# A change to a kernel

A Trainium2 kernel in Tile. Each change is traced through the code before it is run; then its result is given, and at the end why.

## The inputs

From the reference program:

~~~python
kernel_name = 'mk_cond_seq_d2_seqx_r4_d7c5d6'
~~~

The reference program's inputs, by name, type and shape:

~~~text
x: float32 [64, 64, 512]
itok_B_17_1546: int32 [64]
itok_B_1_2: int32 [64]
_lenS: int32 [64]
L0_cond_Wq: float32 [512, 512]
L0_cond_Wk: float32 [512, 512]
L0_cond_Wv: float32 [512, 512]
L0_cond_Wp: float32 [512, 512]
L0_cond_bp: float32 [512]
L0_cond_cW1: float32 [512, 2048]
L0_cond_cb1: float32 [2048]
L0_cond_cW2: float32 [2048, 512]
L0_cond_cb2: float32 [512]
L0_cond_mW1: float32 [1024, 2048]
L0_cond_mb1: float32 [2048]
L0_cond_mW2: float32 [2048, 512]
L0_cond_mb2: float32 [512]
L1_cond_W_down: float32 [3, 512, 256]
L1_cond_b_down: float32 [3, 256]
L1_cond_W_up: float32 [3, 256, 512]
L1_cond_b_up: float32 [3, 512]
L1_cond_gamma: float32 [3, 512]
L1_cond_beta: float32 [3, 512]
~~~

## The kernel

This version passes the check below.

~~~python
from contextlib import ExitStack
import concourse.bass as bass
import concourse.tile as tile
from concourse import mybir
from concourse.bass import ds, ts
from concourse.masks import make_identity
from concourse._compat import with_exitstack
F32 = mybir.dt.float32
F32R = mybir.dt.float32r
I32 = mybir.dt.int32
AF = mybir.ActivationFunctionType
ALU = mybir.AluOpType
AX = mybir.AxisListType
PSUM = bass.MemoryType.PSUM
DRAM = bass.MemoryType.DRAM
P = 128
B, T, V = 64, 64, 512
H = 2048
NTOK = B * T
NB = 512
NBLK = NTOK // NB
BPB = NB // T
C = V // P
R, KD = 3, 256
NQ = NTOK // P
OOB = 8192
LN_EPS = 1e-5
NSLOT = 43
LAG = 2
@with_exitstack
def rec_kernel(ctx: ExitStack, tc: tile.TileContext, a: dict, out: bass.AP):
    nc = tc.nc
    xf = a["x"].rearrange("b t v -> (b t) v")
    outf = out.rearrange("b t v -> (b t) v")
    sc = V ** -0.5
    const = ctx.enter_context(tc.tile_pool(name="const", bufs=1))
    pool = ctx.enter_context(tc.tile_pool(name="slots", bufs=NSLOT))
    op = ctx.enter_context(tc.tile_pool(name="op", bufs=1))
    dram = ctx.enter_context(tc.tile_pool(name="dram", bufs=1, space=DRAM))
    acc = ctx.enter_context(tc.tile_pool(name="acc", bufs=1, space=PSUM))
    rot = ctx.enter_context(tc.tile_pool(name="rot", bufs=4, space=PSUM))
    uid = [0]
    def nm(s):
        uid[0] += 1
        return f"{s}{uid[0]}"
    def ptile():
        return rot.tile([P, NB], F32, tag="rot", name=nm("rot"))
    def acctile(m):
        return acc.tile([P, NB], F32, tag=f"acc{m}", name=nm(f"acc{m}_"))
    def slot(dt=F32R):
        return pool.tile([P, 2, NB], dt, tag="slot", name=nm("slot"))
    def otile():
        return op.tile([P, NB], F32, tag="o", bufs=4, name=nm("o"))
    def rtile():
        return op.tile([P, NB], F32, tag="raw", bufs=4, name=nm("raw"))
    def gtile():
        return op.tile([P, NB], F32, tag="g32", bufs=2, name=nm("g32"))
    def f(ap):
        return ap.bitcast(F32)
    def mm3(ps, wH, wL, xH, xL, start, stop):
        nc.tensor.matmul(ps, wH, xH, start=start, stop=False)
        nc.tensor.matmul(ps, wH, xL, start=False, stop=False)
        nc.tensor.matmul(ps, wL, xH, start=False, stop=stop)
    def split_psum(t, ps):
        nc.scalar.copy(t[:, 0, :], ps)
        nc.vector.tensor_tensor(t[:, 1, :], ps, f(t[:, 0, :]), ALU.subtract)
    def split_sbuf(t, src):
        nc.vector.tensor_copy(t[:, 0, :], src)
        nc.vector.tensor_tensor(t[:, 1, :], src, f(t[:, 0, :]), ALU.subtract)
    def load_split(src, k=1):
        r = rtile()
        nc.sync.dma_start(r.rearrange("p (k h) -> p k h", k=k), src)
        t = slot()
        split_sbuf(t, r)
        return t
    ident = const.tile([P, P], F32, name="ident")
    make_identity(nc, ident)
    xT_d = [[dram.tile([P, 2, NB], F32, name=f"xT_d{n}_{h}") for h in range(2)] for n in range(NBLK)]
    attn_d = [[dram.tile([P, 2, NB], F32, name=f"attn_d{n}_{h}") for h in range(2)] for n in range(NBLK)]
    cms_d = [[dram.tile([P, NB], F32, name=f"cms_d{n}_{c}") for c in range(C)] for n in range(NBLK)]
    part_d = [[dram.tile([P, NB], F32, name=f"part_d{n}_{c}") for c in range(C)] for n in range(NBLK)]
    x1_d = dram.tile([NBLK, P, C, NB], F32, name="x1_d")
    def load_rows(W):
        res = []
        for h in range(2):
            t = slot(F32)
            nc.sync.dma_start(t, W[h * 2 * P : (h + 1) * 2 * P, :].rearrange("(c p) v -> p c v", p=P))
            res.append(t)
        return res
    raw_w = {w: load_rows(a["L0_cond_" + w]) for w in ("Wq", "Wk", "Wv")}
    wp_raw = load_rows(a["L0_cond_Wp"])
    nbp, ncb1, ncb2, nmb1, nmb2 = 0, 4, 20, 24, 40
    biasT = const.tile([P, 44], F32, name="biasT")
    bdT = const.tile([P, R * 2], F32, name="bdT")
    onehotT = const.tile([P, C, B], F32, name="onehotT")
    sidx = const.tile([P, NQ], I32, name="sidx")
    gidx = const.tile([P, NQ], I32, name="gidx")
    fidx = const.tile([P, R, 4], I32, name="fidx")
    bdsel = const.tile([P, 2, NBLK], F32, name="bdsel")
    rolei = const.tile([1, NBLK], I32, name="rolei")
    fblk = const.tile([1, R], I32, name="fblk")
    with tc.tile_pool(name="tab", bufs=1) as tab:
        def iota(shape, pattern, base=0, cm=0):
            ti = tab.tile(shape, I32, name=nm("ii"))
            nc.gpsimd.iota(ti, pattern, base=base, channel_multiplier=cm)
            tf = tab.tile(shape, F32, name=nm("if"))
            nc.vector.tensor_copy(tf, ti)
            return tf
        rl_i = tab.tile([B, 1], I32, name="rl_i")
        nc.scalar.dma_start(rl_i, a["itok_B_1_2"].rearrange("(b o) -> b o", o=1))
        code_i = tab.tile([B, 1], I32, name="code_i")
        nc.scalar.dma_start(code_i, a["itok_B_17_1546"].rearrange("(b o) -> b o", o=1))
        brow = tab.tile([44, P], F32, name="brow")
        for off, n, key in ((nbp, 4, "bp"), (ncb1, 16, "cb1"), (ncb2, 4, "cb2"), (nmb1, 16, "mb1"), (nmb2, 4, "mb2")):
            nc.scalar.dma_start(brow[off : off + n, :], a["L0_cond_" + key].rearrange("(c p) -> c p", p=P))
        bdrow = tab.tile([R * 2, P], F32, name="bdrow")
        nc.scalar.dma_start(bdrow, a["L1_cond_b_down"].rearrange("r (c p) -> (r c) p", p=P))
        rl = tab.tile([B, 1], F32, name="rl")
        nc.vector.tensor_copy(rl, rl_i)
        neg = tab.tile([B, 1], F32, name="neg")
        nc.vector.tensor_scalar(neg, rl, 0.0, float(R), ALU.is_lt, ALU.mult)
        rw = tab.tile([B, 1], F32, name="rw")
        nc.vector.tensor_tensor(rw, rl, neg, ALU.add)
        rc = tab.tile([B, 1], F32, name="rc")
        nc.vector.tensor_scalar(rc, rw, 0.0, float(R - 1), ALU.max, ALU.min)
        r3 = iota([B, R], [[1, R]])
        roh = tab.tile([B, R], F32, name="roh")
        nc.vector.tensor_scalar(roh, r3, rc, None, ALU.is_equal)
        ones = tab.tile([B, P], F32, name="ones")
        nc.vector.memset(ones, 1.0)
        before = tab.tile([B, B], F32, name="before")
        nc.vector.memset(before, 1.0)
        nc.gpsimd.affine_select(
            out=before, in_=before, compare_op=ALU.is_gt, fill=0.0, base=0, pattern=[[1, B]], channel_multiplier=-1
        )
        ps_c = ptile()
        nc.tensor.matmul(ps_c[:, :R], ones, roh, start=True, stop=True)
        ps_r = ptile()
        nc.tensor.matmul(ps_r[:B, :R], before, roh, start=True, stop=True)
        st = tab.tile([P, R], F32, name="st")
        nc.vector.memset(st, 0.0)
        nc.vector.tensor_copy(st[:, 1:2], ps_c[:, 0:1])
        nc.vector.tensor_tensor(st[:, 2:3], ps_c[:, 1:2], st[:, 1:2], ALU.add)
        pos3 = tab.tile([B, R], F32, name="pos3")
        nc.vector.tensor_tensor(pos3, ps_r[:B, :R], st[:B, :], ALU.add)
        posm = tab.tile([B, R], F32, name="posm")
        nc.vector.tensor_tensor(posm, pos3, roh, ALU.mult)
        pos = tab.tile([B, 1], F32, name="pos")
        nc.vector.reduce_sum(pos, posm, axis=AX.X)
        sf = iota([B, B], [[1, B]])
        M = tab.tile([B, B], F32, name="M")
        nc.vector.tensor_scalar(M, sf, pos, None, ALU.is_equal)
        row_f = iota([B, P], [[0, 2], [1, T]], cm=T)
        lo = tab.tile([B, 2, P], F32, name="lo")
        nc.vector.memset(lo, 0.0)
        nc.vector.tensor_copy(lo[:, 0, :T], row_f[:, :T])
        nc.vector.tensor_copy(lo[:, 1, T:], row_f[:, T:])
        Mv = M.rearrange("b (q e) -> b e q", e=2)
        ps = ptile()
        nc.tensor.matmul(ps[:, :NQ], lo[:, 0, :], Mv[:, 0, :], start=True, stop=False)
        nc.tensor.matmul(ps[:, :NQ], lo[:, 1, :], Mv[:, 1, :], start=False, stop=True)
        rows = tab.tile([P, NQ], F32, name="rows")
        nc.vector.tensor_copy(rows, ps[:, :NQ])
        nc.vector.tensor_copy(gidx, rows)
        ps = ptile()
        nc.tensor.transpose(ps[:, :44], brow, ident[:44, :44])
        nc.vector.tensor_copy(biasT, ps[:, :44])
        ps = ptile()
        nc.tensor.transpose(ps[:, : R * 2], bdrow, ident[: R * 2, : R * 2])
        nc.vector.tensor_copy(bdT, ps[:, : R * 2])
        b8 = iota([P, NBLK], [[BPB, NBLK]])
        ge1 = tab.tile([P, NBLK], F32, name="ge1")
        nc.vector.tensor_scalar(ge1, b8, st[:, 1:2], None, ALU.is_ge)
        brole = tab.tile([P, NBLK], F32, name="brole")
        nc.vector.scalar_tensor_tensor(brole, b8, st[:, 2:3], ge1, ALU.is_ge, ALU.add)
        nc.vector.tensor_copy(rolei, brole[:1, :])
        beq = tab.tile([P, R, NBLK], F32, name="beq")
        for r in range(R):
            nc.vector.tensor_scalar(beq[:, r, :], brole, float(r), None, ALU.is_equal)
        for k in range(2):
            nc.vector.tensor_scalar(bdsel[:, k, :], beq[:, 0, :], bdT[:, k : k + 1], None, ALU.mult)
            for r in range(1, R):
                nc.vector.scalar_tensor_tensor(
                    bdsel[:, k, :], beq[:, r, :], bdT[:, 2 * r + k : 2 * r + k + 1], bdsel[:, k, :], ALU.mult, ALU.add
                )
        s_i = tab.tile([P, NQ], I32, name="s_i")
        nc.gpsimd.iota(s_i[:T, :], [[2, NQ]], base=0, channel_multiplier=0)
        nc.gpsimd.iota(s_i[T:, :], [[2, NQ]], base=1, channel_multiplier=0)
        spos = tab.tile([P, NQ], F32, name="spos")
        nc.vector.tensor_copy(spos, s_i)
        pg1 = tab.tile([P, NQ], F32, name="pg1")
        nc.vector.tensor_scalar(pg1, spos, st[:, 1:2], None, ALU.is_ge)
        prole = tab.tile([P, NQ], F32, name="prole")
        nc.vector.scalar_tensor_tensor(prole, spos, st[:, 2:3], pg1, ALU.is_ge, ALU.add)
        ok = tab.tile([P, NQ], F32, name="ok")
        nc.vector.tensor_tensor(
            ok.rearrange("p (n t) -> p n t", t=4),
            prole.rearrange("p (n t) -> p n t", t=4),
            brole.unsqueeze(2).broadcast_to([P, NBLK, 4]),
            ALU.is_equal,
        )
        far = tab.tile([P, NQ], F32, name="far")
        nc.vector.tensor_scalar(far, rows, float(OOB), None, ALU.add)
        nc.vector.scalar_tensor_tensor(sidx, ok, -float(OOB), far, ALU.mult, ALU.add)
        fb_i = tab.tile([P, R], I32, name="fb_i")
        nc.vector.tensor_copy(fb_i, st)
        fb_s = tab.tile([P, R], I32, name="fb_s")
        nc.vector.tensor_scalar(fb_s, fb_i, 3, None, ALU.arith_shift_right)
        fb = tab.tile([P, R], F32, name="fb")
        nc.vector.tensor_copy(fb, fb_s)
        fbc = tab.tile([P, R], F32, name="fbc")
        nc.vector.tensor_scalar(fbc, fb, float(NBLK - 1), None, ALU.min)
        nc.vector.tensor_copy(fblk, fbc[:1, :])
        b1 = iota([P, NBLK], [[1, NBLK]])
        nok = tab.tile([P, NQ], F32, name="nok")
        nc.vector.tensor_scalar(nok, ok, -1.0, 1.0, ALU.mult, ALU.add)
        for r in range(1, R):
            mine = tab.tile([P, NQ], F32, name=nm("mine"))
            nc.vector.scalar_tensor_tensor(mine, prole, float(r), nok, ALU.is_equal, ALU.mult)
            fr = tab.tile([P, NQ], F32, name=nm("fr"))
            nc.vector.scalar_tensor_tensor(fr, mine, -float(OOB), far, ALU.mult, ALU.add)
            bs = tab.tile([P, NBLK], F32, name=nm("bs"))
            nc.vector.tensor_scalar(bs, b1, fbc[:, r : r + 1], None, ALU.is_equal)
            fs = tab.tile([P, NBLK, 4], F32, name=nm("fs"))
            nc.vector.tensor_tensor(
                fs, fr.rearrange("p (n t) -> p n t", t=4), bs.unsqueeze(2).broadcast_to([P, NBLK, 4]), ALU.mult
            )
            fx = tab.tile([P, 4], F32, name=nm("fx"))
            nc.vector.reduce_sum(fx, fs.rearrange("p n t -> p t n"), axis=AX.X)
            nc.vector.tensor_copy(fidx[:, r, :], fx)
        code = tab.tile([B, 1], F32, name="code")
        nc.vector.tensor_copy(code, code_i)
        cm = tab.tile([B, B], F32, name="cm")
        nc.vector.tensor_scalar(cm, M, code, None, ALU.mult)
        ps = ptile()
        nc.tensor.matmul(ps[:, :B], ones, cm, start=True, stop=True)
        codes = tab.tile([P, B], F32, name="codes")
        nc.vector.tensor_copy(codes, ps[:, :B])
        pidx = iota([P, C], [[P, C]], cm=1)
        for c in range(C):
            nc.vector.tensor_scalar(onehotT[:, c, :], codes, pidx[:, c : c + 1], None, ALU.is_equal)
    st0 = ExitStack()
    s0 = st0.enter_context(tc.tile_pool(name="s0", bufs=1, reuse_waits="tile"))
    def transposed(w):
        res = []
        for cd in range(C):
            ps = ptile()
            for ci in range(C):
                nc.tensor.transpose(ps[:, ts(ci, P)], raw_w[w][ci // 2][:, ci % 2, ts(cd, P)], ident)
            t = slot()
            split_psum(t, ps)
            res.append(t)
        return res
    def fold(lT, rr):
        res = []
        for ci in range(C):
            ps = acctile(ci)
            for cd in range(C):
                mm3(ps, lT[cd][:, 0, ts(ci, P)], lT[cd][:, 1, ts(ci, P)], rr[cd][:, 0, :], rr[cd][:, 1, :], cd == 0, cd == C - 1)
            t = slot()
            split_psum(t, ps)
            res.append(t)
        return res
    wqT = transposed("Wq")
    wkT = transposed("Wk")
    A = fold(wqT, wkT)
    wvT = transposed("Wv")
    wp = []
    for cd in range(C):
        t = slot()
        split_sbuf(t, wp_raw[cd // 2][:, cd % 2, :])
        wp.append(t)
    WVP = fold(wvT, wp)
    pbd = []
    for i in range(2):
        t = s0.tile([P, 4, P], F32, name=f"pbd{i}")
        nc.vector.memset(t, 0.0)
        pbd.append(t)
    S = {}
    def st_load(n):
        xn = [slot(F32) for _ in range(2)]
        for t in range(4):
            nc.gpsimd.indirect_dma_start(
                out=xn[t // 2][:, t % 2, :],
                out_offset=None,
                in_=xf,
                in_offset=bass.IndirectOffsetOnAxis(ap=gidx[:, 4 * n + t : 4 * n + t + 1], axis=0),
            )
        S[n] = {"xn": xn}
    def st_T(n):
        d = S[n]
        d["x32"], d["xs"] = [], []
        for c in range(C):
            if c % 2 == 0:
                d["x32"].append(slot(F32))
            ps = ptile()
            for t in range(4):
                nc.tensor.transpose(ps[:, ts(t, P)], d["xn"][t // 2][:, t % 2, ts(c, P)], ident)
            x32 = d["x32"][c // 2][:, c % 2, :]
            nc.scalar.copy(x32, ps)
            xs = slot()
            split_sbuf(xs, x32)
            d["xs"].append(xs)
            if c % 2:
                nc.sync.dma_start(xT_d[n][c // 2], d["x32"][c // 2])
    def st_Q(n):
        d = S[n]
        d["t32"] = []
        for j in range(C):
            if j % 2 == 0:
                d["t32"].append(slot(F32))
            ps = acctile(j)
            for k in range(C):
                mm3(ps, A[k][:, 0, ts(j, P)], A[k][:, 1, ts(j, P)], d["xs"][k][:, 0, :], d["xs"][k][:, 1, :], k == 0, k == C - 1)
            nc.scalar.copy(d["t32"][j // 2][:, j % 2, :], ps)
    def st_S(n):
        d = S[n]
        ps = ptile()
        for t in range(4):
            for k in range(C):
                nc.tensor.matmul(
                    ps[:, ts(t, P)],
                    d["t32"][k // 2][:, k % 2, ts(t, P)],
                    d["x32"][k // 2][:, k % 2, ts(t, P)],
                    start=k == 0,
                    stop=k == C - 1,
                )
        mx = s0.tile([P, 4], F32, tag="mx", bufs=2, name=nm("mx"))
        e = s0.tile([P, 4, T], F32, tag="e", bufs=2, name=nm("e"))
        psv = ps.rearrange("p (t q) -> p t q", q=P)
        for h in range(2):
            hp = slice(h * T, (h + 1) * T)
            nc.vector.reduce_max(mx[hp, :], psv[hp, :, hp], axis=AX.X)
        for h in range(2):
            hp = slice(h * T, (h + 1) * T)
            nc.vector.tensor_tensor(
                e[hp], psv[hp, :, hp], mx[hp, :].unsqueeze(2).broadcast_to([T, 4, T]), ALU.subtract
            )
        nc.scalar.activation(e, e, AF.Exp, scale=sc)
        sm = s0.tile([P, 4], F32, tag="sm", bufs=2, name=nm("sm"))
        nc.vector.reduce_sum(sm, e, axis=AX.X)
        rs = s0.tile([P, 4], F32, tag="rs", bufs=2, name=nm("rs"))
        nc.vector.reciprocal(rs, sm)
        for h in range(2):
            hp = slice(h * T, (h + 1) * T)
            nc.vector.tensor_tensor(
                pbd[n % 2][hp, :, hp], e[hp], rs[hp, :].unsqueeze(2).broadcast_to([T, 4, T]), ALU.mult
            )
    def st_PA(n):
        d = S[n]
        ps = ptile()
        for t in range(4):
            nc.tensor.transpose(ps[:, ts(t, P)], pbd[n % 2][:, t, :], ident)
        pT = gtile()
        nc.vector.tensor_copy(pT, ps)
        d["as"] = []
        for c in range(C):
            ps = ptile()
            for t in range(4):
                nc.tensor.matmul(ps[:, ts(t, P)], d["xn"][t // 2][:, t % 2, ts(c, P)], pT[:, ts(t, P)], start=True, stop=True)
            as_ = slot()
            split_psum(as_, ps)
            d["as"].append(as_)
    def st_O(n):
        d = S.pop(n)
        for j in range(C):
            ps = acctile(j)
            for k in range(C):
                mm3(ps, WVP[k][:, 0, ts(j, P)], WVP[k][:, 1, ts(j, P)], d["as"][k][:, 0, :], d["as"][k][:, 1, :], k == 0, k == C - 1)
            o = otile()
            nc.scalar.activation(o, ps, AF.Identity, bias=biasT[:, nbp + j : nbp + j + 1])
            nc.sync.dma_start(attn_d[n][j // 2][:, j % 2, :], o)
    def load_w1(W, k0, j):
        return load_split(W[k0 * P : (k0 + C) * P, ts(j, P)].rearrange("(k p) h -> p k h", p=P), C)
    def load_w2(W, j):
        return load_split(W[ts(j, P), :].unsqueeze(1))
    def load_chunk(st, j):
        W1, W2, nk = st["W"]
        st["w1"][j] = [load_w1(W1, k, j) for k in range(0, nk, C)]
        st["w2"][j] = load_w2(W2, j)
    cW1, cW2 = a["L0_cond_cW1"], a["L0_cond_cW2"]
    mW1, mW2 = a["L0_cond_mW1"], a["L0_cond_mW2"]
    def half(d, n, c):
        return d[n][c // 2][:, c % 2, :]
    def ins_cms(n):
        return [half(attn_d, n, c) for c in range(C)]
    def ins_mod(n):
        return ins_cms(n) + cms_d[n]
    Wd, Wu = a["L1_cond_W_down"], a["L1_cond_W_up"]
    def new_item(n, role=None):
        it = dict(n=n, role=role, x=[], xs=[], h={}, wd=[], wu=[], bc={})
        if role is None:
            it["bd"] = [bdsel[:, k, n : n + 1] for k in range(2)]
            it["idx"] = [sidx[:, 4 * n + q : 4 * n + q + 1] for q in range(4)]
        else:
            it["bd"] = [bdT[:, 2 * role + k : 2 * role + k + 1] for k in range(2)]
            it["idx"] = [fidx[:, role, q : q + 1] for q in range(4)]
        return it
    def role_slice(it):
        if it["role"] is not None:
            return slice(it["role"], it["role"] + 1)
        return ds(nc.sync.value_load(rolei[:1, it["n"] : it["n"] + 1], min_val=0, max_val=R - 1), 1)
    def l1_wdown(it):
        r = role_slice(it)
        for s in range(2):
            src = Wd[r, s * 2 * P : (s + 1) * 2 * P, :].rearrange("o (c p) k -> p (o c) k", p=P)
            it["wd"].append(load_split(src, 2))
    def l1_wup(it):
        r = role_slice(it)
        for s in range(2):
            it["wu"].append(load_split(Wu[r, ts(s, P), :].rearrange("o p v -> p o v")))
        for key in ("b_up", "gamma", "beta"):
            t = late.tile([P, V], F32, tag=key, name=nm(key))
            nc.sync.dma_start(t, a["L1_cond_" + key][r, :].broadcast_to([P, V]))
            it["bc"][key] = t
    def l1_fetch(it):
        nb = ds(nc.sync.value_load(fblk[:1, it["role"] : it["role"] + 1], min_val=0, max_val=NBLK - 1), 1)
        for c in range(C):
            o = otile()
            nc.sync.dma_start(o, x1_d[nb, :, c, :].rearrange("o p t -> p (o t)"))
            t = slot()
            split_sbuf(t, o)
            it["x"].append(o)
            it["xs"].append(t)
    def l1_down(it, k):
        ps = ptile()
        for c in range(C):
            w = it["wd"][c // 2]
            o = (c % 2) * KD + k * P
            mm3(ps, w[:, 0, o : o + P], w[:, 1, o : o + P], it["xs"][c][:, 0, :], it["xs"][c][:, 1, :], c == 0, c == C - 1)
        g32 = gtile()
        nc.scalar.activation(g32, ps, AF.Gelu, bias=it["bd"][k])
        t = slot()
        split_sbuf(t, g32)
        it["h"][k] = t
    def l1_up(it, q):
        pt = ptile()
        for c in range(C):
            nc.tensor.transpose(pt[:, ts(c, P)], it["x"][c][:, ts(q, P)], ident)
        y = late.tile([P, V], F32, tag="y", bufs=2, name=nm("y"))
        nc.vector.tensor_tensor(y, pt, it["bc"]["b_up"], ALU.add)
        ps = ptile()
        for k in range(2):
            w, h = it["wu"][k], it["h"][k]
            mm3(ps, h[:, 0, ts(q, P)], h[:, 1, ts(q, P)], w[:, 0, :], w[:, 1, :], k == 0, k == 1)
        nc.vector.tensor_tensor(y, ps, y, ALU.add)
        small = lambda s, w=1, dt=F32: late.tile([P, w], dt, tag=s, bufs=2, name=nm(s))
        stt = small("stt", 6)
        nc.vector.bn_stats(stt, y)
        mv = small("mv", 2)
        nc.vector.bn_aggr(mv, stt)
        ve = small("ve")
        nc.vector.tensor_scalar(ve, mv[:, 1:2], LN_EPS, None, ALU.add)
        hv = small("hv")
        nc.vector.tensor_scalar(hv, ve, -0.5, None, ALU.mult)
        bits = small("bits")
        nc.vector.tensor_copy(bits, ve.bitcast(I32))
        ri = small("ri", 1, I32)
        nc.vector.tensor_scalar(ri, bits, -0.5, 1597463007.0, ALU.mult, ALU.add)
        r = ri.bitcast(F32)
        for _ in range(4):
            sq = small("sq")
            nc.vector.tensor_tensor(sq, r, r, ALU.mult)
            sv = small("sv")
            nc.vector.tensor_tensor(sv, sq, hv, ALU.mult)
            rn = small("rn")
            nc.vector.scalar_tensor_tensor(rn, sv, 1.5, r, ALU.add, ALU.mult)
            r = rn
        nc.vector.scalar_tensor_tensor(y, y, mv[:, 0:1], it["bc"]["gamma"], ALU.subtract, ALU.mult)
        nc.vector.scalar_tensor_tensor(y, y, r, it["bc"]["beta"], ALU.mult, ALU.add)
        nc.gpsimd.indirect_dma_start(
            out=outf,
            out_offset=bass.IndirectOffsetOnAxis(ap=it["idx"][q], axis=0),
            in_=y,
            in_offset=None,
            bounds_check=NTOK - 1,
            oob_is_err=False,
        )
    def epi_cms(n, m, ps):
        o = otile()
        nc.vector.scalar_tensor_tensor(
            o.rearrange("p (b t) -> p b t", t=T),
            ps.rearrange("p (b t) -> p b t", t=T),
            biasT[:, ncb2 + m : ncb2 + m + 1],
            onehotT[:, m, n * BPB : (n + 1) * BPB].unsqueeze(2).broadcast_to([P, BPB, T]),
            ALU.add,
            ALU.add,
        )
        nc.sync.dma_start(cms_d[n][m], o)
    def epi_2a(n, m, ps):
        o = otile()
        nc.sync.dma_start(o, cms_d[n][m])
        x = otile()
        nc.sync.dma_start(x, half(xT_d, n, m))
        nc.vector.scalar_tensor_tensor(o, ps, biasT[:, nmb2 + m : nmb2 + m + 1], o, ALU.add, ALU.add)
        nc.vector.tensor_tensor(o, o, x, ALU.add)
        nc.sync.dma_start(part_d[n][m], o)
    parts = {}
    items = [new_item(n) for n in range(NBLK)]
    def fetch_parts(n):
        parts[n] = []
        for m in range(C):
            o = otile()
            nc.sync.dma_start(o, part_d[n][m])
            parts[n].append(o)
    def epi_2b(n, m, ps):
        o = parts[n][m]
        nc.vector.tensor_tensor(o, ps, o, ALU.add)
        nc.vector.tensor_scalar(o, o, 0.0, 1.0, ALU.max, ALU.min)
        nc.sync.dma_start(x1_d[n, :, m, :], o)
        t = slot()
        split_sbuf(t, o)
        items[n]["x"].append(o)
        items[n]["xs"].append(t)
    pend = []
    def l2(item):
        st, n, j, g, accs, first, last = item
        w2 = st["w2"][j]
        for m in range(C):
            if first:
                accs.append(acctile(m))
            mm3(accs[m], w2[:, 0, ts(m, P)], w2[:, 1, ts(m, P)], g[:, 0, :], g[:, 1, :], first, last)
        if last:
            for m in range(C):
                st["epi"](n, m, accs[m])
    def run_stage(st, nxt, hook):
        j0, nj = st["j"]
        nk = st["W"][2]
        for n in range(NBLK):
            xs = [load_split(d.unsqueeze(1)) for d in st["ins"](n)]
            accs = []
            for j in range(j0, j0 + nj):
                hook(n, j - j0)
                ps = ptile()
                for k in range(nk):
                    w = st["w1"][j][k // C]
                    kk = k % C
                    mm3(ps, w[:, 0, ts(kk, P)], w[:, 1, ts(kk, P)], xs[k][:, 0, :], xs[k][:, 1, :], k == 0, k == nk - 1)
                g32 = gtile()
                nc.scalar.activation(g32, ps, AF.Gelu, bias=biasT[:, st["b"] + j : st["b"] + j + 1])
                g = slot()
                split_sbuf(g, g32)
                pend.append((st, n, j, g, accs, j == j0, j == j0 + nj - 1))
                if len(pend) > LAG:
                    l2(pend.pop(0))
        if nxt is not None:
            for j in range(nxt["j"][0], nxt["j"][0] + nxt["j"][1]):
                load_chunk(nxt, j)
    s_cms = dict(W=(cW1, cW2, C), j=(0, 16), b=ncb1, ins=ins_cms, epi=epi_cms, w1={}, w2={})
    s_2a = dict(W=(mW1, mW2, 2 * C), j=(0, 8), b=nmb1, ins=ins_mod, epi=epi_2a, w1={}, w2={})
    s_2b = dict(W=(mW1, mW2, 2 * C), j=(8, 8), b=nmb1, ins=ins_mod, epi=epi_2b, w1={}, w2={})
    st_load(0)
    st_load(1)
    st_T(0)
    st_Q(0)
    st_S(0)
    st_load(2)
    st_T(1)
    for n in range(NBLK):
        if n + 1 < NBLK:
            st_Q(n + 1)
        st_PA(n)
        if n + 1 < NBLK:
            st_S(n + 1)
        if n + 3 < NBLK:
            st_load(n + 3)
        if n + 2 < NBLK:
            st_T(n + 2)
        st_O(n)
        if n >= 1:
            load_chunk(s_cms, n - 1)
    st0.close()
    for j in range(NBLK - 1, 16):
        load_chunk(s_cms, j)
    late = ctx.enter_context(tc.tile_pool(name="late", bufs=1, reuse_waits="tile"))
    def hook_2b(n, i):
        if n:
            it = items[n - 1]
            if i == 1:
                l1_wdown(it)
            elif i in (3, 4):
                l1_down(it, i - 3)
                if i == 4:
                    l1_wup(it)
            elif i in (5, 6):
                for q in range(2 * (i - 5), 2 * (i - 4)):
                    l1_up(it, q)
        if i == (7 if n else 2):
            fetch_parts(n)
    def no_hook(n, i):
        pass
    run_stage(s_cms, s_2a, no_hook)
    run_stage(s_2a, s_2b, no_hook)
    run_stage(s_2b, None, hook_2b)
    last = [items[NBLK - 1]] + [new_item(None, r) for r in range(1, R)]
    l1_wdown(last[0])
    while pend:
        l2(pend.pop(0))
    for it in last:
        if it["role"] is not None:
            l1_fetch(it)
            l1_wdown(it)
        for k in range(2):
            l1_down(it, k)
        l1_wup(it)
        for q in range(4):
            l1_up(it, q)
_INS = [
    "x", "itok_B_17_1546", "itok_B_1_2",
    "L0_cond_Wq", "L0_cond_Wk", "L0_cond_Wv", "L0_cond_Wp", "L0_cond_bp",
    "L0_cond_cW1", "L0_cond_cb1", "L0_cond_cW2", "L0_cond_cb2",
    "L0_cond_mW1", "L0_cond_mb1", "L0_cond_mW2", "L0_cond_mb2",
    "L1_cond_W_down", "L1_cond_b_down", "L1_cond_W_up", "L1_cond_b_up", "L1_cond_gamma", "L1_cond_beta",
]
def kernel(**inputs):
    import numpy as _np
    import concourse.bacc as _bacc
    import concourse.tile as _tile
    from concourse import mybir as _mybir
    from concourse.bass_utils import run_bass_kernel_spmd as _run
    nc = _bacc.Bacc("TRN2", target_bir_lowering=False, num_devices=1)
    arrays, aps = {}, {}
    for name in _INS:
        v = _np.ascontiguousarray(inputs[name])
        arrays[f"in_{name}_dram"] = v
        aps[name] = nc.dram_tensor(f"in_{name}_dram", v.shape, _mybir.dt.from_np(v.dtype), kind="ExternalInput").ap()
    out = nc.dram_tensor("out_0_dram", (B, T, V), _mybir.dt.float32, kind="ExternalOutput").ap()
    with _tile.TileContext(nc) as tc:
        rec_kernel(tc, aps, out)
    r = _run(nc, [arrays], core_ids=[0])
    return r.results[0]["out_0_dram"]
~~~

## The check

Each version is built for the chip and then run in the instruction-level simulator with its race detector on. The run must end, and the outputs must be finite and agree with the reference within bounds. A version can fail by a data race, a semaphore race, a deadlock, NaN or inf, wrong values, a read of memory that it has not written, or a refusal by the build. The simulator fills memory that was never written with NaN and refuses most reads of bytes that still belong to an earlier tile. Tile gives a tile its slot at its first write; tiles of one tag take their slots in the order in which the code first writes them, while other ready work may be reordered; a deadlock over slots is found when the kernel is built.

## Change 1, to the kernel above

~~~diff
--- before.py
+++ after.py
@@ -25,7 +25,9 @@
 NQ = NTOK // P
 OOB = 8192
 LN_EPS = 1e-5
-NSLOT = 43
+NSLOT = 44
+NIT = NBLK + 2
+FBMAX = 5
 LAG = 2
 @with_exitstack
 def rec_kernel(ctx: ExitStack, tc: tile.TileContext, a: dict, out: bass.AP):
@@ -95,10 +97,10 @@
     onehotT = const.tile([P, C, B], F32, name="onehotT")
     sidx = const.tile([P, NQ], I32, name="sidx")
     gidx = const.tile([P, NQ], I32, name="gidx")
-    fidx = const.tile([P, R, 4], I32, name="fidx")
-    bdsel = const.tile([P, 2, NBLK], F32, name="bdsel")
-    rolei = const.tile([1, NBLK], I32, name="rolei")
-    fblk = const.tile([1, R], I32, name="fblk")
+    fidx = const.tile([P, 2, 4], I32, name="fidx")
+    bdsel = const.tile([P, 2, NIT], F32, name="bdsel")
+    rolei = const.tile([1, NIT], I32, name="rolei")
+    fblk = const.tile([1, 2], I32, name="fblk")
     with tc.tile_pool(name="tab", bufs=1) as tab:
         def iota(shape, pattern, base=0, cm=0):
             ti = tab.tile(shape, I32, name=nm("ii"))
@@ -137,12 +139,38 @@
         nc.tensor.matmul(ps_c[:, :R], ones, roh, start=True, stop=True)
         ps_r = ptile()
         nc.tensor.matmul(ps_r[:B, :R], before, roh, start=True, stop=True)
+        cnt = tab.tile([P, R], F32, name="cnt")
+        nc.vector.tensor_copy(cnt, ps_c[:, :R])
+        col = lambda t, r: t[:, r : r + 1]
+        big = tab.tile([P, R], F32, name="big")
+        nc.vector.tensor_scalar(col(big, 2), col(cnt, 0), col(cnt, 1), col(cnt, 2), ALU.max, ALU.is_le)
+        nc.vector.tensor_scalar(col(big, 0), col(big, 2), -1.0, 1.0, ALU.mult, ALU.add)
+        nc.vector.scalar_tensor_tensor(col(big, 1), col(cnt, 1), col(cnt, 0), col(big, 0), ALU.is_ge, ALU.mult)
+        nc.vector.tensor_tensor(col(big, 0), col(big, 0), col(big, 1), ALU.subtract)
+        ro = tab.tile([P, R], F32, name="ro")
+        nc.vector.tensor_scalar(col(ro, 0), col(big, 0), 2.0, None, ALU.mult)
+        nc.vector.tensor_scalar(col(ro, 1), col(big, 1), 1.0, None, ALU.add)
+        nc.vector.scalar_tensor_tensor(col(ro, 2), col(big, 2), 2.0, col(big, 1), ALU.mult, ALU.add)
+        dif = tab.tile([P, R], F32, name="dif")
+        nc.vector.tensor_scalar(dif, cnt, -1.0, col(cnt, 2), ALU.mult, ALU.add)
+        take = tab.tile([P, R], F32, name="take")
+        nc.vector.tensor_tensor(take, dif, big, ALU.mult)
+        num = tab.tile([P, R], F32, name="num")
+        nc.vector.tensor_tensor(num, take, cnt, ALU.add)
         st = tab.tile([P, R], F32, name="st")
-        nc.vector.memset(st, 0.0)
-        nc.vector.tensor_copy(st[:, 1:2], ps_c[:, 0:1])
-        nc.vector.tensor_tensor(st[:, 2:3], ps_c[:, 1:2], st[:, 1:2], ALU.add)
+        nc.vector.memset(col(st, 0), 0.0)
+        nc.vector.tensor_copy(col(st, 1), col(num, 0))
+        nc.vector.tensor_tensor(col(st, 2), col(num, 0), col(num, 1), ALU.add)
+        own = tab.tile([P, R], F32, name="own")
+        nc.vector.tensor_scalar(own, st, -1.0, col(st, 2), ALU.mult, ALU.add)
+        nc.vector.tensor_tensor(own, own, big, ALU.mult)
+        beg = tab.tile([P, R], F32, name="beg")
+        nc.vector.tensor_tensor(beg, own, st, ALU.add)
+        back = tab.tile([P, 1], F32, name="back")
+        nc.vector.tensor_scalar(back, col(big, 2), col(st, 2), None, ALU.mult)
+        nc.vector.scalar_tensor_tensor(col(beg, 2), col(big, 1), col(st, 1), back, ALU.mult, ALU.add)
         pos3 = tab.tile([B, R], F32, name="pos3")
-        nc.vector.tensor_tensor(pos3, ps_r[:B, :R], st[:B, :], ALU.add)
+        nc.vector.tensor_tensor(pos3, ps_r[:B, :R], beg[:B, :], ALU.add)
         posm = tab.tile([B, R], F32, name="posm")
         nc.vector.tensor_tensor(posm, pos3, roh, ALU.mult)
         pos = tab.tile([B, 1], F32, name="pos")
@@ -171,10 +199,19 @@
         b8 = iota([P, NBLK], [[BPB, NBLK]])
         ge1 = tab.tile([P, NBLK], F32, name="ge1")
         nc.vector.tensor_scalar(ge1, b8, st[:, 1:2], None, ALU.is_ge)
-        brole = tab.tile([P, NBLK], F32, name="brole")
-        nc.vector.scalar_tensor_tensor(brole, b8, st[:, 2:3], ge1, ALU.is_ge, ALU.add)
+        ge2 = tab.tile([P, NBLK], F32, name="ge2")
+        nc.vector.tensor_scalar(ge2, b8, st[:, 2:3], None, ALU.is_ge)
+        bord = tab.tile([P, NBLK], F32, name="bord")
+        nc.vector.tensor_tensor(bord, ge1, ge2, ALU.add)
+        brole = tab.tile([P, NIT], F32, name="brole")
+        bsel = tab.tile([P, NBLK], F32, name="bsel")
+        nc.vector.tensor_scalar(brole[:, :NBLK], bord, 0.0, col(ro, 0), ALU.is_equal, ALU.mult)
+        for k in range(1, R):
+            nc.vector.tensor_scalar(bsel, bord, float(k), col(ro, k), ALU.is_equal, ALU.mult)
+            nc.vector.tensor_tensor(brole[:, :NBLK], brole[:, :NBLK], bsel, ALU.add)
+        nc.vector.tensor_copy(brole[:, NBLK:], ro[:, 1:])
         nc.vector.tensor_copy(rolei, brole[:1, :])
-        beq = tab.tile([P, R, NBLK], F32, name="beq")
+        beq = tab.tile([P, R, NIT], F32, name="beq")
         for r in range(R):
             nc.vector.tensor_scalar(beq[:, r, :], brole, float(r), None, ALU.is_equal)
         for k in range(2):
@@ -190,13 +227,13 @@
         nc.vector.tensor_copy(spos, s_i)
         pg1 = tab.tile([P, NQ], F32, name="pg1")
         nc.vector.tensor_scalar(pg1, spos, st[:, 1:2], None, ALU.is_ge)
-        prole = tab.tile([P, NQ], F32, name="prole")
-        nc.vector.scalar_tensor_tensor(prole, spos, st[:, 2:3], pg1, ALU.is_ge, ALU.add)
+        pord = tab.tile([P, NQ], F32, name="pord")
+        nc.vector.scalar_tensor_tensor(pord, spos, st[:, 2:3], pg1, ALU.is_ge, ALU.add)
         ok = tab.tile([P, NQ], F32, name="ok")
         nc.vector.tensor_tensor(
             ok.rearrange("p (n t) -> p n t", t=4),
-            prole.rearrange("p (n t) -> p n t", t=4),
-            brole.unsqueeze(2).broadcast_to([P, NBLK, 4]),
+            pord.rearrange("p (n t) -> p n t", t=4),
+            bord.unsqueeze(2).broadcast_to([P, NBLK, 4]),
             ALU.is_equal,
         )
         far = tab.tile([P, NQ], F32, name="far")
@@ -208,26 +245,24 @@
         nc.vector.tensor_scalar(fb_s, fb_i, 3, None, ALU.arith_shift_right)
         fb = tab.tile([P, R], F32, name="fb")
         nc.vector.tensor_copy(fb, fb_s)
-        fbc = tab.tile([P, R], F32, name="fbc")
-        nc.vector.tensor_scalar(fbc, fb, float(NBLK - 1), None, ALU.min)
-        nc.vector.tensor_copy(fblk, fbc[:1, :])
+        nc.vector.tensor_copy(fblk, fb[:1, 1:])
         b1 = iota([P, NBLK], [[1, NBLK]])
         nok = tab.tile([P, NQ], F32, name="nok")
         nc.vector.tensor_scalar(nok, ok, -1.0, 1.0, ALU.mult, ALU.add)
         for r in range(1, R):
             mine = tab.tile([P, NQ], F32, name=nm("mine"))
-            nc.vector.scalar_tensor_tensor(mine, prole, float(r), nok, ALU.is_equal, ALU.mult)
+            nc.vector.scalar_tensor_tensor(mine, pord, float(r), nok, ALU.is_equal, ALU.mult)
             fr = tab.tile([P, NQ], F32, name=nm("fr"))
             nc.vector.scalar_tensor_tensor(fr, mine, -float(OOB), far, ALU.mult, ALU.add)
             bs = tab.tile([P, NBLK], F32, name=nm("bs"))
-            nc.vector.tensor_scalar(bs, b1, fbc[:, r : r + 1], None, ALU.is_equal)
+            nc.vector.tensor_scalar(bs, b1, fb[:, r : r + 1], None, ALU.is_equal)
             fs = tab.tile([P, NBLK, 4], F32, name=nm("fs"))
             nc.vector.tensor_tensor(
                 fs, fr.rearrange("p (n t) -> p n t", t=4), bs.unsqueeze(2).broadcast_to([P, NBLK, 4]), ALU.mult
             )
             fx = tab.tile([P, 4], F32, name=nm("fx"))
             nc.vector.reduce_sum(fx, fs.rearrange("p n t -> p t n"), axis=AX.X)
-            nc.vector.tensor_copy(fidx[:, r, :], fx)
+            nc.vector.tensor_copy(fidx[:, r - 1, :], fx)
         code = tab.tile([B, 1], F32, name="code")
         nc.vector.tensor_copy(code, code_i)
         cm = tab.tile([B, B], F32, name="cm")
@@ -387,18 +422,15 @@
     def ins_mod(n):
         return ins_cms(n) + cms_d[n]
     Wd, Wu = a["L1_cond_W_down"], a["L1_cond_W_up"]
-    def new_item(n, role=None):
-        it = dict(n=n, role=role, x=[], xs=[], h={}, wd=[], wu=[], bc={})
-        if role is None:
-            it["bd"] = [bdsel[:, k, n : n + 1] for k in range(2)]
+    def new_item(n):
+        it = dict(n=n, x=[], xs=[], h={}, wd=[], wu=[], bc={})
+        it["bd"] = [bdsel[:, k, n : n + 1] for k in range(2)]
+        if n < NBLK:
             it["idx"] = [sidx[:, 4 * n + q : 4 * n + q + 1] for q in range(4)]
         else:
-            it["bd"] = [bdT[:, 2 * role + k : 2 * role + k + 1] for k in range(2)]
-            it["idx"] = [fidx[:, role, q : q + 1] for q in range(4)]
+            it["idx"] = [fidx[:, n - NBLK, q : q + 1] for q in range(4)]
         return it
     def role_slice(it):
-        if it["role"] is not None:
-            return slice(it["role"], it["role"] + 1)
         return ds(nc.sync.value_load(rolei[:1, it["n"] : it["n"] + 1], min_val=0, max_val=R - 1), 1)
     def l1_wdown(it):
         r = role_slice(it)
@@ -414,7 +446,8 @@
             nc.sync.dma_start(t, a["L1_cond_" + key][r, :].broadcast_to([P, V]))
             it["bc"][key] = t
     def l1_fetch(it):
-        nb = ds(nc.sync.value_load(fblk[:1, it["role"] : it["role"] + 1], min_val=0, max_val=NBLK - 1), 1)
+        k = it["n"] - NBLK
+        nb = ds(nc.sync.value_load(fblk[:1, k : k + 1], min_val=0, max_val=FBMAX), 1)
         for c in range(C):
             o = otile()
             nc.sync.dma_start(o, x1_d[nb, :, c, :].rearrange("o p t -> p (o t)"))
@@ -434,28 +467,35 @@
         split_sbuf(t, g32)
         it["h"][k] = t
     def l1_up(it, q):
+        if q % 2 == 0:
+            it["y"] = it.get("y", []) + [slot(F32)]
+        if q == 0:
+            it["mv"] = late.tile([P, 4, 2], F32, tag="mv", bufs=2, name=nm("mv"))
+        y = it["y"][q // 2][:, q % 2, :]
         pt = ptile()
         for c in range(C):
             nc.tensor.transpose(pt[:, ts(c, P)], it["x"][c][:, ts(q, P)], ident)
-        y = late.tile([P, V], F32, tag="y", bufs=2, name=nm("y"))
         nc.vector.tensor_tensor(y, pt, it["bc"]["b_up"], ALU.add)
         ps = ptile()
         for k in range(2):
             w, h = it["wu"][k], it["h"][k]
             mm3(ps, h[:, 0, ts(q, P)], h[:, 1, ts(q, P)], w[:, 0, :], w[:, 1, :], k == 0, k == 1)
         nc.vector.tensor_tensor(y, ps, y, ALU.add)
-        small = lambda s, w=1, dt=F32: late.tile([P, w], dt, tag=s, bufs=2, name=nm(s))
-        stt = small("stt", 6)
+        stt = late.tile([P, 6], F32, tag="stt", bufs=2, name=nm("stt"))
         nc.vector.bn_stats(stt, y)
-        mv = small("mv", 2)
-        nc.vector.bn_aggr(mv, stt)
+        nc.vector.bn_aggr(it["mv"][:, q, :], stt)
+    def l1_norm(it, qs):
+        mv = it["mv"]
+        w = len(qs)
+        def small(s, dt=F32):
+            return late.tile([P, w], dt, tag=s, bufs=2, name=nm(s))
         ve = small("ve")
-        nc.vector.tensor_scalar(ve, mv[:, 1:2], LN_EPS, None, ALU.add)
+        nc.vector.tensor_scalar(ve, mv[:, qs[0] : qs[0] + w, 1], LN_EPS, None, ALU.add)
         hv = small("hv")
         nc.vector.tensor_scalar(hv, ve, -0.5, None, ALU.mult)
         bits = small("bits")
         nc.vector.tensor_copy(bits, ve.bitcast(I32))
-        ri = small("ri", 1, I32)
+        ri = small("ri", I32)
         nc.vector.tensor_scalar(ri, bits, -0.5, 1597463007.0, ALU.mult, ALU.add)
         r = ri.bitcast(F32)
         for _ in range(4):
@@ -466,16 +506,18 @@
             rn = small("rn")
             nc.vector.scalar_tensor_tensor(rn, sv, 1.5, r, ALU.add, ALU.mult)
             r = rn
-        nc.vector.scalar_tensor_tensor(y, y, mv[:, 0:1], it["bc"]["gamma"], ALU.subtract, ALU.mult)
-        nc.vector.scalar_tensor_tensor(y, y, r, it["bc"]["beta"], ALU.mult, ALU.add)
-        nc.gpsimd.indirect_dma_start(
-            out=outf,
-            out_offset=bass.IndirectOffsetOnAxis(ap=it["idx"][q], axis=0),
-            in_=y,
-            in_offset=None,
-            bounds_check=NTOK - 1,
-            oob_is_err=False,
-        )
+        for i, q in enumerate(qs):
+            y = it["y"][q // 2][:, q % 2, :]
+            nc.vector.scalar_tensor_tensor(y, y, mv[:, q, 0:1], it["bc"]["gamma"], ALU.subtract, ALU.mult)
+            nc.vector.scalar_tensor_tensor(y, y, r[:, i : i + 1], it["bc"]["beta"], ALU.mult, ALU.add)
+            nc.gpsimd.indirect_dma_start(
+                out=outf,
+                out_offset=bass.IndirectOffsetOnAxis(ap=it["idx"][q], axis=0),
+                in_=y,
+                in_offset=None,
+                bounds_check=NTOK - 1,
+                oob_is_err=False,
+            )
     def epi_cms(n, m, ps):
         o = otile()
         nc.vector.scalar_tensor_tensor(
@@ -496,7 +538,7 @@
         nc.vector.tensor_tensor(o, o, x, ALU.add)
         nc.sync.dma_start(part_d[n][m], o)
     parts = {}
-    items = [new_item(n) for n in range(NBLK)]
+    items = [new_item(n) for n in range(NIT)]
     def fetch_parts(n):
         parts[n] = []
         for m in range(C):
@@ -523,29 +565,6 @@
         if last:
             for m in range(C):
                 st["epi"](n, m, accs[m])
-    def run_stage(st, nxt, hook):
-        j0, nj = st["j"]
-        nk = st["W"][2]
-        for n in range(NBLK):
-            xs = [load_split(d.unsqueeze(1)) for d in st["ins"](n)]
-            accs = []
-            for j in range(j0, j0 + nj):
-                hook(n, j - j0)
-                ps = ptile()
-                for k in range(nk):
-                    w = st["w1"][j][k // C]
-                    kk = k % C
-                    mm3(ps, w[:, 0, ts(kk, P)], w[:, 1, ts(kk, P)], xs[k][:, 0, :], xs[k][:, 1, :], k == 0, k == nk - 1)
-                g32 = gtile()
-                nc.scalar.activation(g32, ps, AF.Gelu, bias=biasT[:, st["b"] + j : st["b"] + j + 1])
-                g = slot()
-                split_sbuf(g, g32)
-                pend.append((st, n, j, g, accs, j == j0, j == j0 + nj - 1))
-                if len(pend) > LAG:
-                    l2(pend.pop(0))
-        if nxt is not None:
-            for j in range(nxt["j"][0], nxt["j"][0] + nxt["j"][1]):
-                load_chunk(nxt, j)
     s_cms = dict(W=(cW1, cW2, C), j=(0, 16), b=ncb1, ins=ins_cms, epi=epi_cms, w1={}, w2={})
     s_2a = dict(W=(mW1, mW2, 2 * C), j=(0, 8), b=nmb1, ins=ins_mod, epi=epi_2a, w1={}, w2={})
     s_2b = dict(W=(mW1, mW2, 2 * C), j=(8, 8), b=nmb1, ins=ins_mod, epi=epi_2b, w1={}, w2={})
@@ -567,37 +586,106 @@
         if n + 2 < NBLK:
             st_T(n + 2)
         st_O(n)
-        if n >= 1:
-            load_chunk(s_cms, n - 1)
+        if n >= 2:
+            load_chunk(s_cms, n - 2)
     st0.close()
-    for j in range(NBLK - 1, 16):
+    late = ctx.enter_context(tc.tile_pool(name="late", bufs=1, reuse_waits="tile"))
+    xin = {}
+    def fetch_in(st, n):
+        xin[id(st), n] = [load_split(d.unsqueeze(1)) for d in st["ins"](n)]
+    def run_stage(st, nxt, hook):
+        j0, nj = st["j"]
+        nk = st["W"][2]
+        for n in range(NBLK):
+            xs = xin.pop((id(st), n))
+            accs = []
+            for j in range(j0, j0 + nj):
+                hook(n, j - j0)
+                ps = ptile()
+                for k in range(nk):
+                    w = st["w1"][j][k // C]
+                    kk = k % C
+                    mm3(ps, w[:, 0, ts(kk, P)], w[:, 1, ts(kk, P)], xs[k][:, 0, :], xs[k][:, 1, :], k == 0, k == nk - 1)
+                g32 = gtile()
+                nc.scalar.activation(g32, ps, AF.Gelu, bias=biasT[:, st["b"] + j : st["b"] + j + 1])
+                g = slot()
+                split_sbuf(g, g32)
+                pend.append((st, n, j, g, accs, j == j0, j == j0 + nj - 1))
+                if len(pend) > LAG:
+                    l2(pend.pop(0))
+    def hook_cms(n, i):
+        if n < NBLK - 1:
+            if i == 12:
+                fetch_in(s_cms, n + 1)
+            return
+        if i == 4:
+            fetch_in(s_2a, 0)
+        for c in range(8):
+            if i == (3 * c + 9) // 2 + 1:
+                load_chunk(s_2a, c)
+    def hook_2a(n, i):
+        if n < NBLK - 1:
+            if i == 5:
+                fetch_in(s_2a, n + 1)
+            return
+        if n == NBLK - 1:
+            if i == 1:
+                fetch_in(s_2b, 0)
+            if i >= 3:
+                load_chunk(s_2b, 8 + i - 3)
+    def l1_step(it, i):
+        if i == 0:
+            l1_wdown(it)
+        elif i in (2, 3):
+            l1_down(it, i - 2)
+            if i == 3:
+                l1_wup(it)
+        elif i in (4, 5):
+            for q in range(2 * (i - 4), 2 * (i - 3)):
+                l1_up(it, q)
+            if i == 5:
+                l1_norm(it, range(4))
+    def hook_2b(n, i):
+        if n == 0:
+            if i < 3:
+                load_chunk(s_2b, 13 + i)
+            if i == 3:
+                fetch_parts(0)
+        elif n < NBLK - 1:
+            l1_step(items[n - 1], i - 1)
+        if n < NBLK - 1:
+            if i == 7:
+                fetch_parts(n + 1)
+            if i == 6:
+                fetch_in(s_2b, n + 1)
+            return
+        last = items[NBLK - 2]
+        if i == 1:
+            l1_wdown(last)
+            l1_wup(last)
+        if i == 2:
+            l1_down(last, 0)
+            l1_down(last, 1)
+        if i == 3:
+            for q in range(4):
+                l1_up(last, q)
+            l1_norm(last, range(4))
+    for j in range(6, 16):
         load_chunk(s_cms, j)
-    late = ctx.enter_context(tc.tile_pool(name="late", bufs=1, reuse_waits="tile"))
-    def hook_2b(n, i):
-        if n:
-            it = items[n - 1]
-            if i == 1:
-                l1_wdown(it)
-            elif i in (3, 4):
-                l1_down(it, i - 3)
-                if i == 4:
-                    l1_wup(it)
-            elif i in (5, 6):
-                for q in range(2 * (i - 5), 2 * (i - 4)):
-                    l1_up(it, q)
-        if i == (7 if n else 2):
-            fetch_parts(n)
-    def no_hook(n, i):
-        pass
-    run_stage(s_cms, s_2a, no_hook)
-    run_stage(s_2a, s_2b, no_hook)
+        if j == 6:
+            fetch_in(s_cms, 0)
+    run_stage(s_cms, s_2a, hook_cms)
+    for c in range(7, 8):
+        if c not in s_2a["w1"]:
+            load_chunk(s_2a, c)
+    run_stage(s_2a, s_2b, hook_2a)
     run_stage(s_2b, None, hook_2b)
-    last = [items[NBLK - 1]] + [new_item(None, r) for r in range(1, R)]
-    l1_wdown(last[0])
+    it = items[NBLK - 1]
+    l1_wdown(it)
     while pend:
         l2(pend.pop(0))
-    for it in last:
-        if it["role"] is not None:
+    for it in (items[NBLK], items[NBLK + 1], items[NBLK - 1]):
+        if it["n"] >= NBLK:
             l1_fetch(it)
             l1_wdown(it)
         for k in range(2):
@@ -605,6 +693,7 @@
         l1_wup(it)
         for q in range(4):
             l1_up(it, q)
+        l1_norm(it, range(4))
 _INS = [
     "x", "itok_B_17_1546", "itok_B_1_2",
     "L0_cond_Wq", "L0_cond_Wk", "L0_cond_Wv", "L0_cond_Wp", "L0_cond_bp",
~~~

### Trace

1. The diff in order.
   - Constants: `NSLOT` goes 43 to 44; `NIT` = 10 and `FBMAX` = 5 are new.
   - const pool: `fidx` becomes [P,2,4], `bdsel` [P,2,10], `rolei` [1,10], `fblk` [1,2].
   - tab pool: new tiles `cnt`, `big`, `ro`, `dif`, `take`, `num`, `own`, `beg`, `back` place the largest role last. `bord`/`pord` hold order positions and `brole` holds roles.
   - `fb` loses its clamp, and `fidx` is indexed by `r - 1`.
   - `new_item` takes n up to 9; `l1_fetch` reads `fblk[n - NBLK]`.
   - `l1_up` puts `y` in the slot tag. `l1_norm` is split out, and the small tiles are widened to 4 columns.
   - `run_stage` moves and takes its inputs from `xin`; the hooks prefetch inputs and weight chunks.
   - `load_chunk` starts at n = 2 in the attention loop.
   - The tail runs `(items[NBLK], items[NBLK + 1], items[NBLK - 1])`.
   - The `o`, `raw`, `g32`, `rot` and `acc` tags keep their counts.

2. Do the role tables hold? If cnt = (30, 20, 14), then `big` = (1, 0, 0), `ro` = (2, 1, 0), `num` = (14, 20, 30) and `st` = (0, 14, 34). `beg` for role 0 is 34, for role 1 it is 14, and for role 2 it is 0·14 + 0 = 0. Those match the order 2, 1, 0. If role 1 is largest, `ro` = (0, 2, 1) and `beg[2]` = `st[1]`, which also matches. If role 2 is largest, the order is unchanged. Ties go to one role only.

3. Can the unclamped `fb` leave range? The largest of three counts summing to 64 is at least 22, so `st[2]` is at most 42 and 42 >> 3 = 5 = `FBMAX`. `st[1]` is no larger. The index stays in bounds.

4. Is everything written before it is read? `brole[:, :NBLK]` and `brole[:, NBLK:]` together cover ten columns before `rolei` and `beq` read them. `bdsel` is built over all ten. `fidx[:, 0]` and `fidx[:, 1]` are written for r = 1, 2. In `l1_norm`, `mv[:, 0:4, 1]` is filled by four `bn_aggr` calls before use. No unwritten read appears.

5. Space, in bytes per partition at 32-byte padding. Slots: 44·4096 = 180224. op: 10·2048 = 20480. const: 512+192+32+1024+128+128+32+96+64+32 = 2240. These total 202944. `tab` sums to about 8384, giving 211328. `late` is 3·2048 + 9·2·32 = 6720, giving 209664. The Trainium skill gives about 208 KiB (212992) usable, so both fit.

6. Slot-tag pressure in the stages.
   - cms middle block: 32 weight tiles, 4 inputs, 2 pending `g`, 4 prefetched and 1 new `g` make 43.
   - cms n = 7, i = 4: w1 12, w2 14, g 2, xs 4, plus 8 inputs is 40, then 41 with the new `g`. At i = 5 the peak is 42; at i = 14 it is 42 again.
   - 2a middle block: 24 + 8 + 2 + 8 + 1 = 43. In 2a n = 7, i = 1 the peak is 41.
   - Chunks 8 to 12 load in 2a and 13 to 15 at 2b i = 0, 1, 2, before use at i = 5, 6, 7.

   None of these exceeds 44 before the 2b item work.

7. The `o` tag during 2b: `otile` has `bufs=4`. `fetch_parts(0)` at n = 0, i = 3 takes all four. `epi_2b` does `o = parts[n][m]` and `items[n]["x"].append(o)`, so those tiles live until the transposes in `l1_up`. `fetch_parts(1)` now comes at n = 0, i = 7, before item 0's `l1_up` at n = 1, i = 5 and 6. Does this lock? Item 0's slot and rot tiles come in code before any tile that depends on `parts[1]`, namely the `split_sbuf` in `epi_2b(1)` at n = 2. Item 0 can therefore proceed while the fetch waits, and its transposes release the buffers. The pattern repeats through n = 6, where `fetch_parts(7)` waits for item 6's `l1_up` at n = 7, i = 3. These waits resolve.

8. The tail. After `while pend: l2(pend.pop(0))`, `epi_2b` has run for block 7, and all four `o` buffers belong to `items[7]["x"]`. Their last readers are `nc.tensor.transpose(pt[:, ts(c, P)], it["x"][c][:, ts(q, P)], ident)` for q = 0..3 of item 7. The loop takes item 8 first. `l1_fetch(items[8])` runs `o = otile()` then `nc.sync.dma_start(o, x1_d[nb, :, c, :]...)`, the fifth live tile of a four-buffer tag. It must wait for item 7's four transposes on that buffer.

9. Could item 7 run ahead and free it, as in step 7? Its `l1_up` comes third in the loop. Its `pt = ptile()` is a `rot` tile, and tiles of one tag are first written in code order. Ahead of it in `rot` is item 8's `ps = ptile()` in `l1_down`, whose matmuls read `it["xs"][c]`. Those come from `split_sbuf(t, o)` on the very `o` that cannot get a buffer. So item 7's transpose waits on item 8's matmul, which waits on item 8's `o`, which waits on item 7's transpose.

10. A second edge closes the same ring. Item 7's `h` tiles are `slot()` tiles, coded after item 8's `t = slot()`, whose first write reads the blocked `o`. Is there another source of an `o` buffer? `epi_cms` and `epi_2a` tiles are finished, and the DMA of block 7 to `x1_d` is only one accessor of the held tiles. No other tile holds a buffer. The earlier version ran `items[NBLK - 1]` first, so its `x` was released before any role fetch; the new order removes that.

11. Weighing: the riskiest arithmetic and slot totals close. The ring in steps 8 to 10 does not depend on data or timing: four buffers are held by item 7, and item 8 asks for one before item 7 can read them out. The order within the tags leaves no schedule around it. The build should find the cycle before any value is computed.

Verdict before the run: it deadlocks (chance of passing: 3 in 100).

### Result

The version deadlocked.

~~~text
DeadlockException: Deadlock detected!
Tile o2253_15137 (needed by I-15138, InstDMACopy from kernel.py::453) is waiting for a slot of tag 'o' of pool 'op' (bufs=4); all of that tag's slots are held by o2158_14444, o2159_14446, o2160_14448, o2161_14450.
If the tiles on a line above must be live at the same time, raise bufs= for their tag or give some of them another tag.
  line 717, in kernel: with _tile.TileContext(nc) as tc:
~~~

## Trying a fix

Step 8 found this: o2253_15137, asked for at line 453, is item 8's first fetch tile, and the four holders, o2158_14444 to o2161_14450, are item 7's `x` tiles; step 9 closes the ring. A repair must let item 7's transposes precede that fetch.

~~~diff
--- before.py
+++ after.py
@@ -685,5 +685,5 @@
     while pend:
         l2(pend.pop(0))
-    for it in (items[NBLK], items[NBLK + 1], items[NBLK - 1]):
+    for it in (items[NBLK - 1], items[NBLK], items[NBLK + 1]):
         if it["n"] >= NBLK:
             l1_fetch(it)
~~~

Item 7 now takes its `rot` and slot tiles before any fetch, so its transposes release all four `o` buffers; items 8 and 9 then follow in turn. No tile is added, so the space total stands, and each item sets its own `b_up`, `gamma` and `beta` after the previous `l1_norm`. The three items write distinct rows, so order does not alter values. What remains is a fault in the role tables or the widened normalisation that the build error hid, a small risk. Chance of passing: 93 in 100.

The patched version passed the check.

The build now completes and the outputs agree, so the run confirms that running `items[NBLK - 1]` first cures the fault for the check; the patched version was not run on a chip. It gives up one part of the change, placing the two extra items ahead of the last block's item, and keeps the rest. It does not show that four `o` buffers would serve another order. That a repair must let item 7's transposes precede the fetch is too narrow: the message also names a larger `bufs` or another tag.

## Why change 1 failed

The deciding rule is the stated slot rule: tiles of one tag are first written in code order. A request for a fifth live tile of a four-buffer tag therefore needs a holder's last reader that can run without passing any tile of its own tags that waits on that request.

In the kernel before the change, the tail loop began with `items[NBLK - 1]`, whose transposes stood in code before both fetches.

On a chip. The build stops while the instructions are being ordered, so no program exists and nothing reaches a chip.

The trace in hindsight. The forecast was right. Steps 8 and 9 decided it: the fifth tile of a four-slot tag, and the `rot` order behind it.

Step 2 is false in "`num` = (14, 20, 30)". With `dif` = (-16, -6, 0) and `big` = (1, 0, 0), `num` is (14, 20, 14). Only its first two columns are read, so `st` = (0, 14, 34) stands.

Step 6 stopped before the 2b item work, so slot pressure there was left uncounted. The failing run said nothing of values. The patched version passes with that item work, the waits of step 7 and the role tables untouched, so they hold for the inputs of the check.

To carry over. When a change puts a request for a tile of one tag ahead, in code, of the last readers of that tag's live tiles, count live tiles against `bufs` at that request. Then check whether those readers can run earlier, given code-order first writes in every tag that they, or the work they depend on, use.
